# A change to a kernel

A Trainium2 kernel in raw Bass. Each change is traced through the code before it is run; then its result is given, and at the end why.

## The inputs

From the reference program:

~~~python
kernel_name = 'mk_conv_seq_d2_conv_nhwc512_r2_66afb5'
~~~

The reference program's inputs, by name, type and shape:

~~~text
x: float32 [2, 32, 32, 256]
L0_conv_gamma: float32 [256]
L0_conv_beta: float32 [256]
L0_conv_wq: float32 [256, 256]
L0_conv_bq: float32 [256]
L0_conv_wk: float32 [256, 256]
L0_conv_bk: float32 [256]
L0_conv_wv: float32 [256, 256]
L0_conv_bv: float32 [256]
L0_conv_wp: float32 [256, 256]
L0_conv_bp: float32 [256]
L1_conv_gn_gamma: float32 [256]
L1_conv_gn_beta: float32 [256]
L1_conv_wq: float32 [256, 256]
L1_conv_bq: float32 [256]
L1_conv_wk: float32 [256, 256]
L1_conv_bk: float32 [256]
L1_conv_wv: float32 [256, 256]
L1_conv_bv: float32 [256]
L1_conv_wo: float32 [256, 256]
L1_conv_bo: float32 [256]
~~~

## The kernel

This version passes the check below. Parts that the changes do not touch are left out, as marked.

~~~python
from contextlib import ExitStack
import concourse.bass as bass
from concourse import mybir
F32 = mybir.dt.float32
F32R = mybir.dt.float32r
ALU = mybir.AluOpType
ACT = mybir.ActivationFunctionType
AX_X = mybir.AxisListType.X
P = 128
GROUPS = 32
EPS = (1e-5, 1e-6)
BANK = 512
VECTORS = ("gamma", "beta", "bv", "bq", "bk", "bp")
WIDE = VECTORS[3:]
def two_attention_layers(nc, x, layers, vectors, out):
    IMAGES, N, C = x.shape
    LAYERS = len(layers)
    UNITS = IMAGES * LAYERS
    KC = C // P
    NB = N // P
    HALVES = N // BANK
    CHUNKS = UNITS * HALVES
    QB = BANK // P
    SQ = 32
    BLOCKS = BANK // SQ
    QUARTERS = P // SQ
    BY_PE = 1
    BY_KEYS = 5
    W_COPIES = 2 * QUARTERS
    PER_GROUP = C // GROUPS
    WX = C + 2
    VX = 2 * C + 2
    SCALE = C ** -0.5
    NV = len(VECTORS)
    NR = NB // 2
    TQ = KC * HALVES
    RING = 7
    TILES = 12
    MOVED = 16 * QUARTERS * KC
    P_TILES = 16
    assert C == 256 and N == 1024 and IMAGES == 2 and LAYERS == 2
    x_rows = x.rearrange("b (k p) c -> b p k c", k=NB)
    vectors_of_layer = vectors.rearrange("(a l v) c -> a l v c", a=1, v=NV)
    out_rows = out.rearrange("b (k p) c -> b p k c", k=NB)
    def tile_of(c, kb):
        return (c * NB + kb) % TILES
    def exp_of(c, kb):
        return (c * NB + kb) % P_TILES
# ... lines 49 to 72 left out
    between = nc.dram_tensor("between", [IMAGES, N, C], F32, kind="Internal").ap()
    with ExitStack() as ctx:
        def sb(name, shape, dt=F32, stack=ctx):
            return stack.enter_context(nc.sbuf_tensor(name, shape, dt))
        def ps(name):
            return ctx.enter_context(nc.psum_tensor(name, [P, BANK], F32))
        def sem(name):
            return ctx.enter_context(nc.semaphore(name))
        ident = sb("ident", [P, P])
        group_mean = sb("group_mean", [P, P])
        minus_half = sb("minus_half", [P, KC])
        xnat = sb("xnat", [P, IMAGES, NB, C])
        vec_cols = sb("vec_cols", [P, KC, LAYERS * NV])
        A_hi = sb("A_hi", [P, LAYERS, KC, C], F32R)
        A_lo = sb("A_lo", [P, LAYERS, KC, C], F32R)
        Wx_hi = sb("Wx_hi", [P, LAYERS, KC, WX], F32R)
        Wx_lo = sb("Wx_lo", [P, LAYERS, KC, WX], F32R)
        U0, D0, NATT = 0, KC, KC + 1
        att = sb("att", [P, LAYERS, NATT])
        eps = sb("eps", [P, LAYERS])
        out_bias = sb("out_bias", [P, LAYERS, C])
        moved = sb("moved", [P, KC, NB, QUARTERS, SQ])
        xraw = sb("xraw", [P, KC, N])
        xn_hi = sb("xn_hi", [P, KC, N], F32R)
        xn_lo = sb("xn_lo", [P, KC, N], F32R)
        t_hi = sb("t_hi", [P, KC, N], F32R)
        t_lo = sb("t_lo", [P, KC, N], F32R)
        V = [sb(f"V{i}", [P, NB, VX], F32R) for i in range(2)]
        w_row = sb("w_row", [P, NB])
        R = sb("R", [P, BANK])
        neg_max = sb("neg_max", [P, QB])
        neg_less = sb("neg_less", [P, QB])
        neg_shift = sb("neg_shift", [P, QB])
        folded = sb("folded", [P, 2, BLOCKS])
        w_query = sb("w_query", [2 * SQ, HALVES, BLOCKS])
        spread = sb("spread", [P, BLOCKS])
        S = sb("S", [P, TILES, BANK])
        row_inv = sb("row_inv", [P, 2])
        bn = sb("bn", [P, KC, NR, 6])
        mv = sb("mv", [P, KC, 2])
        gmean = sb("gmean", [P, KC])
# ... lines 114 to 124 left out
        with ExitStack() as early:
# ... lines 126 to 128 left out
            wide = sb("wide", [P, LAYERS, len(WIDE), C], stack=early)
            wqT = sb("wqT", [P, LAYERS, KC, C], stack=early)
            wkT_bk = sb("wkT_bk", [P, LAYERS, KC, C + 1], stack=early)
            wvT = sb("wvT", [P, LAYERS, KC, C], stack=early)
            products = sb("products", [P, LAYERS, NATT, C], stack=early)
        P_hi = sb("P_hi", [P, P_TILES, BANK], F32R)
        P_lo = sb("P_lo", [P, P_TILES, BANK], F32R)
        ring = [ps(f"ring{i}") for i in range(RING)]
        X = ps("X")
        def bank_of(*tile):
            return ring[ring_place[tile] % RING]
        ld_x = [[sem(f"ld_x{b}_{r}") for r in range(NR)] for b in range(IMAGES)]
        ld_w = {(l, k): sem(f"ld_{k}{l}") for l in range(LAYERS) for k in ("wq", "wk", "wv", "wp")}
        st_x = [[sem(f"st_x{b}_{r}") for r in range(NR)] for b in range(IMAGES)]
        mv_x = {(v, r): sem(f"mv_x{v}_{r}") for v in range(1, UNITS) for r in range(NR)}
        ld_vec = sem("ld_vec")
        ld_wide = [sem(f"ld_wide{l}") for l in range(LAYERS)]
        stored = sem("stored")
        po_const = sem("po_const")
        po_bk = sem("po_bk")
        po_resid = sem("po_resid")
        po_r0 = sem("po_r0")
        po_P = sem("po_P")
        po_w = sem("po_w")
        po_xl = sem("po_xl")
        pe_vec = sem("pe_vec")
        pe_wT = sem("pe_wT")
        pe_A = sem("pe_A")
        pe_Wx = sem("pe_Wx")
        pe_ob = sem("pe_ob")
        pe_xT = sem("pe_xT")
        pe_gm = sem("pe_gm")
        pe_gv = sem("pe_gv")
        pe_t = sem("pe_t")
        pe_V = sem("pe_V")
        pe_S = sem("pe_S")
        pe_R = sem("pe_R")
        pe_M = sem("pe_M")
        pe_O = sem("pe_O")
        ac_wT = sem("ac_wT")
        ac_A = sem("ac_A")
        ac_Wx = sem("ac_Wx")
        ac_xT = sem("ac_xT")
        ac_xn = sem("ac_xn")
        ac_xh = sem("ac_xh")
        ac_t = sem("ac_t")
        ac_V = sem("ac_V")
        ac_S = sem("ac_S")
        ac_P = sem("ac_P")
        dv_ones = sem("dv_ones")
        dv_const = sem("dv_const")
        dv_vec = sem("dv_vec")
        dv_A = sem("dv_A")
        dv_Wx = sem("dv_Wx")
        dv_ob = sem("dv_ob")
        dv_att = sem("dv_att")
        dv_turn = sem("dv_turn")
        dv_bn = sem("dv_bn")
        dv_stat = sem("dv_stat")
        dv_xn = sem("dv_xn")
        dv_xl = sem("dv_xl")
        dv_t = sem("dv_t")
        dv_V = sem("dv_V")
        dv_R = sem("dv_R")
        dv_max = sem("dv_max")
        dv_fold = sem("dv_fold")
        dv_X = sem("dv_X")
        dv_shift = sem("dv_shift")
        dv_D = sem("dv_D")
        dv_inv = sem("dv_inv")
        dv_O = sem("dv_O")
        def mean_bank(v):
            return ring[RING - 1][:, C:C + KC] if v == 0 else bank_of("M", v)[:, 0:KC]
        def variance_bank(v):
            return ring[RING - 1][:, C:C + KC] if v == 0 else bank_of("G", v)[:, 0:KC]
        AGGR, DEV, DEV2, VARC, VARE, R0SQ, RERR, RSTD, GAIN, GMUL, SHIFT = range(1, 12)
        STAT = SHIFT
        def count_R(c, kb):
            return c * (NB - 1) + kb
        def wait_for_x_low(engine, v, quarters):
            if v < IMAGES:
                engine.wait_ge(dv_xl, v * TQ + quarters)
            else:
                engine.wait_ge(po_xl, (v - IMAGES) * TQ + quarters)
        block = ctx.enter_context(nc.Block())
        @block.sync
        def _(sp):
            def load_image(b):
                for r in range(NR):
                    sp.dma_start(xnat[:, b, 2 * r:2 * r + 2, :], x_rows[b, :, 2 * r:2 * r + 2, :]
                                 ).then_inc(ld_x[b][r], 16)
            def load_weights(l, names):
                for name in names:
                    sp.dma_start(w_raw[l, name][:], layers[l][name].rearrange("(k p) d -> p k d", p=P)
                                 ).then_inc(ld_w[l, name], 16)
            def load_wide(l):
                at = VECTORS.index(WIDE[0])
                sp.dma_start(wide[:, l], vectors_of_layer[:, l, at:at + len(WIDE), :].to_broadcast([P, len(WIDE), C])
                             ).then_inc(ld_wide[l], 16)
            load_weights(0, ("wq", "wk"))
            load_image(0)
# ... lines 230 to 234 left out
            def load_moved(v, r, n=1):
                source = x[v] if v < IMAGES else between[v - IMAGES]
                pieces = source.rearrange("(t j) (k a c) -> k a j t c", j=SQ, k=KC, c=SQ)
                place = moved[:, :, :, :, :].rearrange("p k i g c -> p k (i g) c")
                tokens = slice(2 * QUARTERS * r, 2 * QUARTERS * (r + n))
                for k in range(KC):
                    for a in range(QUARTERS):
                        sp.dma_start(place[a * SQ:(a + 1) * SQ, k, tokens, :], pieces[k, a, :, tokens, :]
                                     ).then_inc(mv_x[v, r], 16)
            load_moved(1, 0, NR)
            load_image(1)
            for b in range(IMAGES):
                for r, n in ((0, 2), (2, 1), (3, 1)):
                    for i in range(2 * r, 2 * (r + n)):
                        sp.wait_ge(dv_O, b * NB + i + 1)
                        sp.dma_start(between[b, i * P:(i + 1) * P, :], xnat[:, b, i, :]).then_inc(st_x[b][i // 2], 16)
                    sp.wait_ge(dv_turn, b * NR + r + n)
                    for s in range(r, r + n):
                        sp.wait_ge(st_x[b][s], 32)
# ... lines 254 to 260 left out
        def _(pool):
            nc.gpsimd.memset(ident[:], 1.0).then_inc(po_const, 1)
            nc.gpsimd.memset(group_mean[:], 1.0 / PER_GROUP).then_inc(po_const, 1)
            pool.wait_ge(po_const, 2)
# ... lines 265 to 274 left out
            def power(v):
                pool.wait_ge(dv_stat, v * STAT + VARE)
                nc.gpsimd.tensor_tensor(r0[:], var_e[:], minus_half[:], ALU.pow).then_inc(po_r0, 1)
            def residual(u, i):
                if u == 0:
                    pool.wait_ge(pe_xT, i // 2 + 1)
                elif u < IMAGES:
                    pool.wait_ge(ld_x[u][i // 2], 16)
                else:
                    pool.wait_ge(st_x[u - IMAGES][i // 2], 32)
                rows = xnat[:, u % IMAGES, i, :]
                nc.gpsimd.tensor_tensor(rows, rows, out_bias[:, u // IMAGES, :], ALU.add).then_inc(po_resid, 1)
            def p_low(c, kb):
                pool.wait_ge(ac_P, c * NB + kb + 1)
                nc.gpsimd.tensor_tensor(P_lo[:, exp_of(c, kb), :], S[:, tile_of(c, kb), :],
                                        P_hi[:, exp_of(c, kb), :].bitcast(F32), ALU.subtract).then_inc(po_P, 1)
# ... lines 291 to 304 left out
            def x_low(v, q):
                h, k = divmod(q, KC)
                cols = slice(h * BANK, (h + 1) * BANK)
                pool.wait_ge(ac_xh, v * TQ + q + 1)
                nc.gpsimd.tensor_tensor(xn_lo[:, k, cols], xraw[:, k, cols], xn_hi[:, k, cols].bitcast(F32),
                                        ALU.subtract).then_inc(po_xl, 1)
# ... lines 311 to 315 left out
            power(0)
            pool.wait_ge(dv_ob, 1)
            for u in range(UNITS):
                for i in range(NB):
# ... lines 320 to 332 left out
        def _(act):
            act.dma_start(vec_rows[:], vectors).then_inc(ld_vec, 16)
            def raw_rows(r, bank):
                act.wait_ge(pe_xT, r + 1)
                nc.scalar.copy(xraw[:, :, 2 * r * P:2 * (r + 1) * P], bank[:, :].rearrange("p (k n) -> p k n", k=KC)
                               ).then_inc(ac_xT, 1)
            def weight_transposed(l, n):
                bank, dst = ((ring[4], wqT[:, l]), (ring[5], wkT_bk[:, l, :, 0:C]), (X, wvT[:, l]))[n]
                act.wait_ge(pe_wT, 3 * l + n + 1)
                nc.scalar.copy(dst, bank[:, :].rearrange("p (k c) -> p k c", k=KC)).then_inc(ac_wT, 1)
            def A_high(l, k):
                bank = ring[4 * l + k]
                act.wait_ge(pe_A, KC * l + k + 1)
                nc.scalar.activation(A_hi[:, l, k, :], bank[:, 0:C], ACT.Identity, scale=SCALE)
                nc.scalar.activation(Wx_hi[:, l, k, C:C + 1], bank[:, C:C + 1], ACT.Identity, scale=SCALE
                                     ).then_inc(ac_A, 1)
            def Wx_high(l, k):
                bank = ring[2 + k][:, 0:C] if l == 0 else X[:, k * C:(k + 1) * C]
                act.wait_ge(pe_Wx, KC * l + (k + 1 if l == 0 else KC))
                nc.scalar.copy(Wx_hi[:, l, k, 0:C], bank).then_inc(ac_Wx, 1)
            def normalise(v, q):
                h, k = divmod(q, KC)
                act.wait_ge(dv_stat, v * STAT + SHIFT)
                cols = slice(h * BANK, (h + 1) * BANK)
                nc.scalar.activation(xraw[:, k, cols], xraw[:, k, cols], ACT.Identity, bias=shift[:, k:k + 1],
                                     scale=gain[:, k:k + 1]).then_inc(ac_xn, 1)
            def xn_high(v, q):
                h, k = divmod(q, KC)
                if v:
                    act.wait_ge(pe_S, v * 2 * NB)
                if v:
                    act.wait_ge(ac_xn, (v - 1) * TQ + q + 1)
                else:
                    act.wait_ge(dv_xn, q + 1)
                cols = slice(h * BANK, (h + 1) * BANK)
                nc.scalar.copy(xn_hi[:, k, cols], xraw[:, k, cols]).then_inc(ac_xh, 1)
            weight_transposed(0, 0)
            weight_transposed(0, 1)
            for r in range(NR):
                raw_rows(r, ring[2 + r % 2])
                if r == 1:
                    A_high(0, 0)
            A_high(0, 1)
            weight_transposed(0, 2)
            weight_transposed(1, 0)
            Wx_high(0, 0)
            Wx_high(0, 1)
            weight_transposed(1, 1)
            weight_transposed(1, 2)
            xn_high(0, 0)
            xn_high(0, 1)
            for k in range(KC):
                A_high(1, k)
            xn_high(0, 2)
            xn_high(0, 3)
            def t_high(u, h, k):
                act.wait_ge(pe_t, u * TQ + h * KC + k + 1)
                nc.scalar.activation(t_hi[:, k, h * BANK:(h + 1) * BANK], bank_of("t", u, h, k)[:], ACT.Identity,
                                     bias=att[:, u // IMAGES, U0 + k:U0 + k + 1]).then_inc(ac_t, 1)
            def v_high(u, m):
                if u >= 2:
                    act.wait_ge(pe_O, 2 * (u - 1) * QB)
                act.wait_ge(pe_V, u * NB + m + 1)
                nc.scalar.copy(V[u % 2][:, m, 0:C], bank_of("V", u, m)[:, 0:C]).then_inc(ac_V, 1)
            def score_copy(c, kb):
                if c * NB + kb >= TILES:
                    act.wait_ge(po_P, c * NB + kb - TILES + 1)
                act.wait_ge(pe_S, c * NB + kb + 1)
                nc.scalar.copy(S[:, tile_of(c, kb), :], bank_of("S", c, kb)[:]).then_inc(ac_S, 1)
            def exponentials(c, kb):
                if c > 1:
                    act.wait_ge(pe_O, (c - 1) * QB)
                act.wait_ge(dv_D, c * NB + kb + 1)
                tile = tile_of(c, kb)
                nc.scalar.activation(P_hi[:, exp_of(c, kb), :], S[:, tile, :], ACT.Exp)
                nc.scalar.activation(S[:, tile, :], S[:, tile, :], ACT.Exp).then_inc(ac_P, 1)
# ... lines 409 to 467 left out
        def _(dve):
# ... lines 469 to 472 left out
            for l in range(LAYERS):
                nc.vector.memset(eps[:, l:l + 1], EPS[l])
                for wx in (Wx_hi, Wx_lo):
                    last = nc.vector.memset(wx[:, l, :, C + 1:WX].bitcast(F32), 0.0)
            last.then_inc(dv_const, 1)
            dve.wait_ge(dv_const, 1)
            def statistics_of(v, r):
                if v == 0:
                    dve.wait_ge(ac_xT, r + 1)
                else:
                    if v > 1:
                        wait_for_x_low(dve, v - 1, TQ)
                    dve.wait_ge(mv_x[v, 0 if v == 1 or r == 1 else r], MOVED)
                    nc.vector.transpose(xraw[:, :, 2 * r * P:2 * (r + 1) * P],
                                        moved[:, :, 2 * r:2 * r + 2].rearrange("p k i g c -> p k (i g c)")
                                        ).then_inc(dv_turn, 1)
                    dve.wait_ge(dv_turn, (v - 1) * NR + r + 1)
                for k in range(KC):
                    last = nc.vector.bn_stats(bn[:, k, r, :], xraw[:, k, 2 * r * P:2 * (r + 1) * P])
                last.then_inc(dv_bn, 1)
            def A_low(l, k):
                bank = ring[4 * l + k]
                dve.wait_ge(ac_A, KC * l + k + 1)
                nc.vector.scalar_tensor_tensor(A_lo[:, l, k, :], bank[:, 0:C], SCALE,
                                               A_hi[:, l, k, :].bitcast(F32), ALU.mult, ALU.subtract)
                nc.vector.scalar_tensor_tensor(Wx_lo[:, l, k, C:C + 1], bank[:, C:C + 1], SCALE,
                                               Wx_hi[:, l, k, C:C + 1].bitcast(F32), ALU.mult, ALU.subtract
                                               ).then_inc(dv_A, 1)
            def Wx_low(l, k):
                bank = ring[2 + k][:, 0:C] if l == 0 else X[:, k * C:(k + 1) * C]
                dve.wait_ge(ac_Wx, KC * l + (k + 1 if l == 0 else KC))
                nc.vector.tensor_tensor(Wx_lo[:, l, k, 0:C], bank, Wx_hi[:, l, k, 0:C].bitcast(F32), ALU.subtract
                                        ).then_inc(dv_Wx, 1)
            def attention_vector(l, n):
                bq, bk = (wide[:, l, WIDE.index(name), :] for name in ("bq", "bk"))
                dve.wait_ge(ld_wide[l], 16)
                nc.vector.tensor_tensor_reduce(out=products[:, l, n, :], in0=w_raw[l, "wk"][:, n, :] if n < KC else bk,
                                               in1=bq, scale=SCALE, scalar=0.0, op0=ALU.mult, op1=ALU.add,
                                               accum_out=att[:, l, n:n + 1]).then_inc(dv_att, 1)
            def output_bias(l):
                dve.wait_ge(ld_wide[l], 16)
                dve.wait_ge(pe_ob, LAYERS)
                nc.vector.tensor_tensor(out_bias[:, l, :], ring[RING - 1][:, l * C:(l + 1) * C], wide[:, l, WIDE.index("bp"), :],
                                        ALU.add).then_inc(dv_ob, 1)
            def channel_statistics(v):
                dve.wait_ge(dv_bn, v * NR + NR)
                for k in range(KC):
                    last = nc.vector.bn_aggr(mv[:, k, :], bn[:, k, :, :].rearrange("p b s -> p (b s)"))
                last.then_inc(dv_stat, 1)
            def group_deviation(v):
                at = v * STAT
                dve.wait_ge(pe_gm, v + 1)
                nc.vector.tensor_copy(gmean[:], mean_bank(v))
                dve.wait_ge(dv_stat, at + AGGR)
                nc.vector.tensor_tensor(dev[:], mv[:, :, 0], mean_bank(v), ALU.subtract).then_inc(dv_stat, 1)
                dve.wait_ge(dv_stat, at + DEV)
                nc.vector.tensor_tensor(dev2[:], dev[:], dev[:], ALU.mult).then_inc(dv_stat, 1)
                dve.wait_ge(dv_stat, at + DEV2)
                nc.vector.tensor_tensor(var_c[:], dev2[:], mv[:, :, 1], ALU.add).then_inc(dv_stat, 1)
            def variance(v):
                dve.wait_ge(pe_gv, v + 1)
                nc.vector.tensor_scalar(var_e[:], variance_bank(v), eps[:, v // IMAGES:v // IMAGES + 1], None, ALU.add
                                        ).then_inc(dv_stat, 1)
            def affine_map(v):
                at = v * STAT
                gamma, beta = (vec_cols[:, :, (v // IMAGES) * NV + n] for n in range(2))
                dve.wait_ge(po_r0, v + 1)
                nc.vector.tensor_tensor(r0sq[:], r0[:], r0[:], ALU.mult).then_inc(dv_stat, 1)
                dve.wait_ge(dv_stat, at + R0SQ)
                nc.vector.scalar_tensor_tensor(r_err[:], r0sq[:], -0.5, var_e[:], ALU.mult, ALU.mult
                                               ).then_inc(dv_stat, 1)
                dve.wait_ge(dv_stat, at + RERR)
                nc.vector.scalar_tensor_tensor(rstd[:], r_err[:], 1.5, r0[:], ALU.add, ALU.mult).then_inc(dv_stat, 1)
                dve.wait_ge(dv_stat, at + RSTD)
                nc.vector.tensor_tensor(gain[:], rstd[:], gamma, ALU.mult).then_inc(dv_stat, 1)
                dve.wait_ge(dv_stat, at + GAIN)
                nc.vector.tensor_tensor(gain_mean[:], gain[:], gmean[:], ALU.mult).then_inc(dv_stat, 1)
                dve.wait_ge(dv_stat, at + GMUL)
                nc.vector.tensor_tensor(shift[:], beta, gain_mean[:], ALU.subtract).then_inc(dv_stat, 1)
            def normalise(v, quarters=range(TQ)):
                dve.wait_ge(dv_stat, v * STAT + SHIFT)
                for q in quarters:
                    h, k = divmod(q, KC)
                    cols = slice(h * BANK, (h + 1) * BANK)
                    nc.vector.tensor_scalar(xraw[:, k, cols], xraw[:, k, cols], gain[:, k:k + 1], shift[:, k:k + 1],
                                            ALU.mult, ALU.add).then_inc(dv_xn, 1)
            def xn_low(v, q):
                h, k = divmod(q, KC)
                cols = slice(h * BANK, (h + 1) * BANK)
                dve.wait_ge(ac_xh, v * TQ + q + 1)
                nc.vector.tensor_tensor(xn_lo[:, k, cols], xraw[:, k, cols], xn_hi[:, k, cols].bitcast(F32),
                                        ALU.subtract).then_inc(dv_xl, 1)
            dve.wait_ge(pe_vec, 1)
            nc.vector.tensor_copy(vec_cols[:], X[:, 0:KC * LAYERS * NV].rearrange("p (k r) -> p k r", k=KC)
                                  ).then_inc(dv_vec, 1)
            for r in range(NR):
                statistics_of(0, r)
            channel_statistics(0)
            group_deviation(0)
            A_low(0, 0)
            variance(0)
            A_low(0, 1)
            affine_map(0)
            normalise(0, range(0, 2))
            xn_low(0, 0)
            xn_low(0, 1)
            attention_vector(0, 0)
            attention_vector(0, 1)
            normalise(0, range(2, 4))
            for k in range(KC):
                Wx_low(0, k)
            xn_low(0, 2)
            xn_low(0, 3)
            def t_low(u, h, k):
                dve.wait_ge(ac_t, u * TQ + h * KC + k + 1)
                cols = slice(h * BANK, (h + 1) * BANK)
                nc.vector.scalar_tensor_tensor(t_lo[:, k, cols], bank_of("t", u, h, k)[:],
                                               att[:, u // IMAGES, U0 + k:U0 + k + 1],
                                               t_hi[:, k, cols].bitcast(F32), ALU.add, ALU.subtract).then_inc(dv_t, 1)
            def v_low(u, m):
                bank = bank_of("V", u, m)
                dve.wait_ge(ac_V, u * NB + m + 1)
                nc.vector.tensor_tensor(V[u % 2][:, m, C + 2:VX], bank[:, 0:C], V[u % 2][:, m, 0:C].bitcast(F32),
                                        ALU.subtract)
                nc.vector.tensor_scalar(w_row[:, m:m + 1], bank[:, C:C + 1], att[:, u // IMAGES, D0:D0 + 1], None,
                                        ALU.add).then_inc(dv_V, 1)
            def running_max(c, kb):
                dve.wait_ge(ac_S, c * NB + kb + 1)
                if kb > 1:
                    dve.wait_ge(dv_R, count_R(c, kb - 1))
                earlier = R[:] if kb > 1 else S[:, tile_of(c, 0), :]
                nc.vector.tensor_tensor(R[:], bank_of("S", c, kb)[:], earlier, ALU.max).then_inc(dv_R, 1)
            def query_maxima(c):
                dve.wait_ge(pe_R, c + 1)
                nc.vector.tensor_reduce(neg_max[:], X[:, :].rearrange("p (j n) -> p j n", j=QB), AX_X, ALU.max,
                                        negate=True).then_inc(dv_max, 1)
            def query_shift(c):
                dve.wait_ge(dv_V, c // 2 * NB + (c % 2 + 1) * QB)
                w = w_row[:, (c % 2) * QB:(c % 2 + 1) * QB]
                dve.wait_ge(dv_max, c + 1)
                nc.vector.tensor_tensor(neg_less[:], neg_max[:], w, ALU.subtract).then_inc(dv_shift, 1)
                dve.wait_ge(dv_shift, 2 * c + 1)
                nc.vector.tensor_tensor(neg_shift[:], neg_less[:], w, ALU.add).then_inc(dv_shift, 1)
            def maxima_to_all(c, meanwhile=lambda: None):
                half, quarter, n = 2 * SQ, SQ, c - BY_PE
# ... lines 618 to 640 left out
                nc.vector.tensor_tensor(spread[0:half, :], at[3][0:half], w, ALU.add)
                nc.vector.tensor_tensor(spread[half:P, :], at[3][0:half], w, ALU.add).then_inc(dv_X, 1)
                dve.wait_ge(dv_X, 2 * n + 1)
                nc.vector.transpose(X[:], spread[:, :, None].to_broadcast([P, BLOCKS, SQ])).then_inc(dv_X, 1)
            def shifted(c, kb):
                if c < BY_PE:
                    dve.wait_ge(pe_M, c + 1)
                else:
                    dve.wait_ge(dv_X, 2 * (c - BY_PE) + 2)
                tile = S[:, tile_of(c, kb), :]
                nc.vector.tensor_tensor(tile, X[:], tile, ALU.add).then_inc(dv_D, 1)
            def output(c, j):
                n, bank = c * QB + j, bank_of("O", c, j)
                inv = row_inv[:, n % 2:n % 2 + 1]
                dve.wait_ge(pe_O, n + 1)
                nc.vector.reciprocal(inv, bank[:, C:C + 1]).then_inc(dv_inv, 1)
                dve.wait_ge(po_resid, n + 1)
                dve.wait_ge(dv_inv, n + 1)
                rows = xnat[:, (c // 2) % IMAGES, (c % 2) * QB + j, :]
                nc.vector.scalar_tensor_tensor(rows, bank[:, 0:C], inv, rows, ALU.mult, ALU.add).then_inc(dv_O, 1)
            for k in range(KC):
                t_low(0, 0, k)
            for k in range(KC):
                A_low(1, k)
            attention_vector(0, 2)
            for k in range(KC):
                t_low(0, 1, k)
            for l in range(LAYERS):
                output_bias(l)
            for k in range(KC):
                Wx_low(1, k)
            statistics_of(1, 0)
            for kb in range(1, NB):
                running_max(0, kb)
                if kb >= NR:
                    if kb > NR:
                        attention_vector(1, kb - NR - 1)
                else:
                    statistics_of(1, kb)
                if kb == NR:
                    channel_statistics(1)
            group_deviation(1)
            for m in range(QB):
                v_low(0, m)
# ... lines 685 to 736 left out
                def statistics_again():
                    if more:
                        variance(u + 1)
                        affine_map(u + 1)
# ... lines 741 to 778 left out
        def _(pe):
            def transpose_weight(l, n):
                name, bank = (("wq", ring[4]), ("wk", ring[5]), ("wv", X))[n]
                pe.wait_ge(ld_w[l, name], 16)
                if l:
                    pe.wait_ge(ac_wT, n + 1)
                elif name == "wv":
                    pe.wait_ge(dv_vec, 1)
                for kd in range(KC):
                    for kc in range(KC):
                        last = nc.tensor.transpose(bank[:, kd * C + kc * P:kd * C + (kc + 1) * P],
                                                   w_raw[l, name][:, kc, kd * P:(kd + 1) * P], ident[:])
                last.then_inc(pe_wT, 1)
            def A_product(l, mc):
                bank = ring[4 * l + mc]
                pe.wait_ge(ac_wT, 3 * l + 2)
                pe.wait_ge(po_bk, l + 1)
                for kd in range(KC):
                    last = nc.tensor.matmul(bank[:, 0:C + 1], wqT[:, l, kd, mc * P:(mc + 1) * P],
                                            wkT_bk[:, l, kd, :], start=(kd == 0), stop=(kd == KC - 1))
                last.then_inc(pe_A, 1)
            def Wx_product(l, mc):
                pe.wait_ge(ac_wT, 3 * l + 3)
                pe.wait_ge(ld_w[l, "wp"], 16)
                bank = ring[2 + mc][:, 0:C] if l == 0 else X[:, mc * C:(mc + 1) * C]
                for kd in range(KC):
                    last = nc.tensor.matmul(bank, wvT[:, l, kd, mc * P:(mc + 1) * P],
                                            w_raw[l, "wp"][:, kd, :], start=(kd == 0), stop=(kd == KC - 1))
                last.then_inc(pe_Wx, 1)
            def output_bias(l):
                pe.wait_ge(ld_w[l, "wp"], 16)
                r = l * NV + VECTORS.index("bv")
                for kd in range(KC):
                    last = nc.tensor.matmul(ring[RING - 1][:, l * C:(l + 1) * C], vec_cols[:, kd, r:r + 1].to_broadcast([P, P]),
                                            w_raw[l, "wp"][:, kd, :], start=(kd == 0), stop=(kd == KC - 1))
                last.then_inc(pe_ob, 1)
            def transpose_rows(bank, r):
                for k in range(KC):
                    for i in range(2):
                        last = nc.tensor.transpose(bank[:, (2 * k + i) * P:(2 * k + i + 1) * P],
                                                   xnat[:, 0, 2 * r + i, k * P:(k + 1) * P], ident[:])
                last.then_inc(pe_xT, 1)
            def wait_for_bank(*tile):
                n = ring_place[tile] - RING
                if n < 0:
                    if tile[0] == "S":
                        pe.wait_ge(dv_A, LAYERS * KC)
                    if ring_place[tile] == RING - 1:
                        pe.wait_ge(dv_ob, LAYERS)
                    return
                kind, *at = ring_order[n]
                if kind == "t":
                    pe.wait_ge(dv_t, at[0] * TQ + at[1] * KC + at[2] + 1)
                elif kind == "M":
                    pe.wait_ge(dv_stat, at[0] * STAT + DEV)
                elif kind == "G":
                    pe.wait_ge(dv_stat, at[0] * STAT + VARE)
                elif kind == "V":
                    pe.wait_ge(dv_V, at[0] * NB + at[1] + 1)
                elif kind == "O":
                    pe.wait_ge(dv_O, at[0] * QB + at[1] + 1)
                elif at[1] == 0:
                    pe.wait_ge(ac_S, at[0] * NB + 1)
                else:
                    pe.wait_ge(dv_R, count_R(*at))
            def mean_of_groups(v):
                if v == 0:
                    pe.wait_ge(ac_xT, NR)
                else:
                    wait_for_bank("M", v)
                pe.wait_ge(dv_stat, v * STAT + AGGR)
                nc.tensor.matmul(mean_bank(v), group_mean[:], mv[:, :, 0], start=True, stop=True).then_inc(pe_gm, 1)
            def variance_of_groups(v):
                if v:
                    wait_for_bank("G", v)
                pe.wait_ge(dv_stat, v * STAT + VARC)
                nc.tensor.matmul(variance_bank(v), group_mean[:], var_c[:], start=True, stop=True).then_inc(pe_gv, 1)
            def keep_running(n):
                for _ in range(n):
                    nc.tensor.matmul(ring[RING - 1][:, 0:P], R[:, 0:P], R[:, 0:P], start=True, stop=True)
            pe.wait_ge(dv_ones, 1)
            keep_running(6)
            pe.wait_ge(po_const, 5)
            transpose_weight(0, 0)
            pe.wait_ge(ld_vec, 16)
            for k in range(KC):
                last = nc.tensor.transpose(X[:, k * LAYERS * NV:(k + 1) * LAYERS * NV],
                                           vec_rows[:, k * P:(k + 1) * P], ident[0:LAYERS * NV, 0:LAYERS * NV])
            last.then_inc(pe_vec, 1)
            transpose_weight(0, 1)
            for r in range(NR):
                pe.wait_ge(ld_x[0][r], 16)
                if r >= 2:
                    pe.wait_ge(ac_xT, r - 1)
                transpose_rows(ring[2 + r % 2], r)
                if r < KC:
                    A_product(0, r)
            transpose_weight(0, 2)
            output_bias(0)
            transpose_weight(1, 0)
            mean_of_groups(0)
            Wx_product(0, 0)
            variance_of_groups(0)
            Wx_product(0, 1)
            transpose_weight(1, 1)
            transpose_weight(1, 2)
            pe.wait_ge(dv_stat, VARE)
            output_bias(1)
            for mc in range(KC):
                A_product(1, mc)
            Wx_product(1, 0)
            def t_product(u, h, k):
                l = u // IMAGES
                if k == 0:
                    wait_for_x_low(pe, u, (h + 1) * KC)
                if u == 0:
                    if h == 0:
                        pe.wait_ge(dv_A, KC)
                    else:
                        pe.wait_ge(dv_Wx, KC)
                wait_for_bank("t", u, h, k)
                bank = bank_of("t", u, h, k)
                cols = slice(h * BANK, (h + 1) * BANK)
                mine = slice(k * P, (k + 1) * P)
                for kc in range(KC):
                    nc.tensor.matmul(bank[:], A_lo[:, l, kc, mine], xn_hi[:, kc, cols], start=(kc == 0), stop=False)
                    nc.tensor.matmul(bank[:], A_hi[:, l, kc, mine], xn_lo[:, kc, cols], start=False, stop=False)
                    last = nc.tensor.matmul(bank[:], A_hi[:, l, kc, mine], xn_hi[:, kc, cols],
                                            start=False, stop=(kc == KC - 1))
                last.then_inc(pe_t, 1)
            def values(u, m):
                l = u // IMAGES
                wait_for_bank("V", u, m)
                wait_for_x_low(pe, u, (m // QB + 1) * KC)
                bank = bank_of("V", u, m)[:, 0:WX]
                rows = slice(m * P, (m + 1) * P)
                for kc in range(KC):
                    nc.tensor.matmul(bank, xn_lo[:, kc, rows], Wx_hi[:, l, kc, :], start=(kc == 0), stop=False)
                    nc.tensor.matmul(bank, xn_hi[:, kc, rows], Wx_lo[:, l, kc, :], start=False, stop=False)
                    last = nc.tensor.matmul(bank, xn_hi[:, kc, rows], Wx_hi[:, l, kc, :],
                                            start=False, stop=(kc == KC - 1))
                last.then_inc(pe_V, 1)
            def scores(c, kb):
                u, h = divmod(c, 2)
                pe.wait_ge(dv_t, u * TQ + (h + 1) * KC)
                wait_for_bank("S", c, kb)
                bank = bank_of("S", c, kb)
                keys = slice(kb * P, (kb + 1) * P)
                cols = slice(h * BANK, (h + 1) * BANK)
                for kc in range(KC):
                    nc.tensor.matmul(bank[:], xn_lo[:, kc, keys], t_hi[:, kc, cols], start=(kc == 0), stop=False)
                    nc.tensor.matmul(bank[:], xn_hi[:, kc, keys], t_lo[:, kc, cols], start=False, stop=False)
                    last = nc.tensor.matmul(bank[:], xn_hi[:, kc, keys], t_hi[:, kc, cols],
                                            start=False, stop=(kc == KC - 1))
                last.then_inc(pe_S, 1)
            def maxima_by_query(c):
                pe.wait_ge(dv_R, count_R(c, NB - 1))
                if c:
                    pe.wait_ge(dv_D, c * NB)
                else:
                    pe.wait_ge(dv_Wx, LAYERS * KC)
                for j in range(QB):
                    last = nc.tensor.transpose(X[:, j * P:(j + 1) * P], R[:, j * P:(j + 1) * P], ident[:])
                last.then_inc(pe_R, 1)
            def shift_to_all(c):
                pe.wait_ge(dv_shift, 2 * c + 2)
                for j in range(QB):
                    last = nc.tensor.transpose(X[:, j * P:(j + 1) * P], neg_shift[:, j:j + 1].to_broadcast([P, P]),
                                               ident[:])
                last.then_inc(pe_M, 1)
            def attend(c, j, kb):
                v, tile, mine = V[(c // 2) % 2], exp_of(c, kb), slice(j * P, (j + 1) * P)
                bank = bank_of("O", c, j)
                nc.tensor.matmul(bank[:, 0:C + 2], P_hi[:, tile, mine], v[:, kb, 0:C + 2], start=(kb == 0), stop=False)
                nc.tensor.matmul(bank[:, 0:C], P_hi[:, tile, mine], v[:, kb, C + 2:VX], start=False, stop=False)
                last = nc.tensor.matmul(bank[:, 0:C + 2], P_lo[:, tile, mine], v[:, kb, 0:C + 2],
                                        start=False, stop=(kb == NB - 1))
                if kb == NB - 1:
                    last.then_inc(pe_O, 1)
            def attention(c, behind, statistics=False):
                pe.wait_ge(po_P, (c + 1) * NB)
                for j in range(QB):
                    wait_for_bank("O", c, j)
                    for kb in range(NB):
                        attend(c, j, kb)
                        if statistics and (j, kb) == (0, 6):
                            mean_of_groups(c // 2 + 1)
                        if statistics and (j, kb) == (1, 2):
                            variance_of_groups(c // 2 + 1)
                    if j in behind:
                        behind[j]()
            def attention_by_keys(c, kb):
                pe.wait_ge(po_P, c * NB + kb + 1)
                for j in range(QB):
                    if kb == 0:
                        wait_for_bank("O", c, j)
                    attend(c, j, kb)
            for h in range(HALVES):
                for k in range(KC):
                    t_product(0, h, k)
            Wx_product(1, 1)
            for kb in range(NB):
                scores(0, kb)
            for m in range(NB):
                values(0, m)
                if m == 0:
                    mean_of_groups(1)
                if m == 2:
                    maxima_by_query(0)
                if m == 3:
                    variance_of_groups(1)
                if m == 5:
                    shift_to_all(0)
            for kb in range(NB):
                scores(1, kb)
            for kb in range(NB):
                attention_by_keys(0, kb)
            for k in range(KC):
                t_product(1, 0, k)
            for u in range(1, UNITS):
                before, first, second = 2 * u - 1, 2 * u, 2 * u + 1
                more = u < UNITS - 1
                def second_half():
                    for k in range(KC):
                        t_product(u, 1, k)
                def next_first_half():
                    if more:
                        for k in range(KC):
                            t_product(u + 1, 0, k)
# ... lines 1008 to 1026 left out
def kernel(**inputs):
# ... lines 1028 to 1033 left out
    def dram(name, a):
        a = _np.ascontiguousarray(a)
        arrays[f"in_{name}"] = a
        return nc.dram_tensor(f"in_{name}", a.shape, _mybir.dt.from_np(a.dtype), kind="ExternalInput").ap()
# ... lines 1038 to 1040 left out
    out = nc.dram_tensor("out_0", inputs["x"].shape, _mybir.dt.float32, kind="ExternalOutput").ap()
# ... lines 1042 to 1046 left out
~~~

## The check

Each version is built for the chip and then run in the instruction-level simulator with its race detector on. The run must end, and the outputs must be finite and agree with the reference within bounds. A version can fail by a data race, a semaphore race, a deadlock, NaN or inf, wrong values, a read of memory that it has not written, or a refusal by the build. The simulator fills memory that was never written with NaN and refuses most reads of bytes that still belong to an earlier tile. The race detector takes semaphore waits and drains, with what follows from them, as order. Queue order serves between TensorE's matmuls and transposes, except in the row-tile case below; on another engine it does not order a compute instruction's write after an earlier compute instruction's read, whatever the distance. It also counts as data races, when nothing orders them, two engines on one PSUM bank and 32-partition quadrant, reads included; two matmuls from different row tiles of one tiling mode into one bank and quadrant; and two Pool instructions in which different Q7 cores both read or both write the same 16 partitions, the cores being counted from each operand's start partition. A wait on an engine's compute instruction covers its earlier compute instructions. Most reads of SBUF or PSUM bytes last written under another tensor's name are refused, padding included.

## Change 1, to the kernel above

~~~diff
--- before.py
+++ after.py
@@ -11,7 +11,7 @@
 EPS = (1e-5, 1e-6)
 BANK = 512
 VECTORS = ("gamma", "beta", "bv", "bq", "bk", "bp")
-WIDE = VECTORS[3:]
+WIDE = VECTORS[3:5]
 def two_attention_layers(nc, x, layers, vectors, out):
     IMAGES, N, C = x.shape
     LAYERS = len(layers)
@@ -90,6 +90,7 @@
         U0, D0, NATT = 0, KC, KC + 1
         att = sb("att", [P, LAYERS, NATT])
         eps = sb("eps", [P, LAYERS])
+        bias_col = sb("bias_col", [P, LAYERS, KC])
         out_bias = sb("out_bias", [P, LAYERS, C])
         moved = sb("moved", [P, KC, NB, QUARTERS, SQ])
         xraw = sb("xraw", [P, KC, N])
@@ -156,6 +157,7 @@
         pe_A = sem("pe_A")
         pe_Wx = sem("pe_Wx")
         pe_ob = sem("pe_ob")
+        pe_oa = sem("pe_oa")
         pe_xT = sem("pe_xT")
         pe_gm = sem("pe_gm")
         pe_gv = sem("pe_gv")
@@ -180,6 +182,7 @@
         dv_vec = sem("dv_vec")
         dv_A = sem("dv_A")
         dv_Wx = sem("dv_Wx")
+        dv_oc = sem("dv_oc")
         dv_ob = sem("dv_ob")
         dv_att = sem("dv_att")
         dv_turn = sem("dv_turn")
@@ -197,6 +200,8 @@
         dv_D = sem("dv_D")
         dv_inv = sem("dv_inv")
         dv_O = sem("dv_O")
+        def bias_bank(l):
+            return ring[RING - 1][:, (l + 1) * KC:(l + 2) * KC]
         def mean_bank(v):
             return ring[RING - 1][:, C:C + KC] if v == 0 else bank_of("M", v)[:, 0:KC]
         def variance_bank(v):
@@ -370,14 +375,14 @@
             weight_transposed(0, 1)
             for r in range(NR):
                 raw_rows(r, ring[2 + r % 2])
-                if r == 1:
+                if r == 2:
                     A_high(0, 0)
             A_high(0, 1)
             weight_transposed(0, 2)
             weight_transposed(1, 0)
+            weight_transposed(1, 1)
             Wx_high(0, 0)
             Wx_high(0, 1)
-            weight_transposed(1, 1)
             weight_transposed(1, 2)
             xn_high(0, 0)
             xn_high(0, 1)
@@ -509,11 +514,15 @@
                 nc.vector.tensor_tensor_reduce(out=products[:, l, n, :], in0=w_raw[l, "wk"][:, n, :] if n < KC else bk,
                                                in1=bq, scale=SCALE, scalar=0.0, op0=ALU.mult, op1=ALU.add,
                                                accum_out=att[:, l, n:n + 1]).then_inc(dv_att, 1)
-            def output_bias(l):
-                dve.wait_ge(ld_wide[l], 16)
+            def bias_columns():
                 dve.wait_ge(pe_ob, LAYERS)
-                nc.vector.tensor_tensor(out_bias[:, l, :], ring[RING - 1][:, l * C:(l + 1) * C], wide[:, l, WIDE.index("bp"), :],
-                                        ALU.add).then_inc(dv_ob, 1)
+                for l in range(LAYERS):
+                    nc.vector.tensor_tensor(bias_col[:, l, :], bias_bank(l), vec_cols[:, :, l * NV + VECTORS.index("bp")],
+                                            ALU.add).then_inc(dv_oc, 1)
+            def output_biases():
+                dve.wait_ge(pe_oa, 1)
+                nc.vector.tensor_copy(out_bias[:, :, :], ring[RING - 1][:, :].rearrange("p (l c) -> p l c", l=LAYERS)
+                                      ).then_inc(dv_ob, 1)
             def channel_statistics(v):
                 dve.wait_ge(dv_bn, v * NR + NR)
                 for k in range(KC):
@@ -574,13 +583,14 @@
             A_low(0, 1)
             affine_map(0)
             normalise(0, range(0, 2))
+            Wx_low(0, 0)
             xn_low(0, 0)
             xn_low(0, 1)
             attention_vector(0, 0)
             attention_vector(0, 1)
             normalise(0, range(2, 4))
-            for k in range(KC):
-                Wx_low(0, k)
+            bias_columns()
+            Wx_low(0, 1)
             xn_low(0, 2)
             xn_low(0, 3)
             def t_low(u, h, k):
@@ -665,8 +675,7 @@
             attention_vector(0, 2)
             for k in range(KC):
                 t_low(0, 1, k)
-            for l in range(LAYERS):
-                output_bias(l)
+            output_biases()
             for k in range(KC):
                 Wx_low(1, k)
             statistics_of(1, 0)
@@ -807,11 +816,21 @@
                 last.then_inc(pe_Wx, 1)
             def output_bias(l):
                 pe.wait_ge(ld_w[l, "wp"], 16)
+                if l:
+                    pe.wait_ge(dv_stat, VARE)
                 r = l * NV + VECTORS.index("bv")
-                for kd in range(KC):
-                    last = nc.tensor.matmul(ring[RING - 1][:, l * C:(l + 1) * C], vec_cols[:, kd, r:r + 1].to_broadcast([P, P]),
-                                            w_raw[l, "wp"][:, kd, :], start=(kd == 0), stop=(kd == KC - 1))
+                for k in range(KC):
+                    for kd in range(KC):
+                        last = nc.tensor.matmul(bias_bank(l)[:, k:k + 1], w_raw[l, "wp"][:, kd, k * P:(k + 1) * P],
+                                                vec_cols[:, kd, r:r + 1], start=(kd == 0), stop=(kd == KC - 1))
                 last.then_inc(pe_ob, 1)
+            def output_biases_to_all():
+                pe.wait_ge(dv_oc, LAYERS)
+                for l in range(LAYERS):
+                    for k in range(KC):
+                        last = nc.tensor.transpose(ring[RING - 1][:, l * C + k * P:l * C + (k + 1) * P],
+                                                   bias_col[:, l, k:k + 1].to_broadcast([P, P]), ident[:])
+                last.then_inc(pe_oa, 1)
             def transpose_rows(bank, r):
                 for k in range(KC):
                     for i in range(2):
@@ -824,7 +843,7 @@
                     if tile[0] == "S":
                         pe.wait_ge(dv_A, LAYERS * KC)
                     if ring_place[tile] == RING - 1:
-                        pe.wait_ge(dv_ob, LAYERS)
+                        pe.wait_ge(dv_ob, 1)
                     return
                 kind, *at = ring_order[n]
                 if kind == "t":
@@ -871,26 +890,24 @@
                 if r >= 2:
                     pe.wait_ge(ac_xT, r - 1)
                 transpose_rows(ring[2 + r % 2], r)
-                if r < KC:
-                    A_product(0, r)
+                if r == 0:
+                    A_product(0, 0)
+            A_product(0, 1)
             transpose_weight(0, 2)
             output_bias(0)
+            mean_of_groups(0)
             transpose_weight(1, 0)
-            mean_of_groups(0)
-            Wx_product(0, 0)
+            transpose_weight(1, 1)
             variance_of_groups(0)
-            Wx_product(0, 1)
-            transpose_weight(1, 1)
+            for mc in range(KC):
+                Wx_product(0, mc)
             transpose_weight(1, 2)
-            pe.wait_ge(dv_stat, VARE)
             output_bias(1)
             for mc in range(KC):
                 A_product(1, mc)
             Wx_product(1, 0)
             def t_product(u, h, k):
                 l = u // IMAGES
-                if k == 0:
-                    wait_for_x_low(pe, u, (h + 1) * KC)
                 if u == 0:
                     if h == 0:
                         pe.wait_ge(dv_A, KC)
@@ -901,6 +918,8 @@
                 cols = slice(h * BANK, (h + 1) * BANK)
                 mine = slice(k * P, (k + 1) * P)
                 for kc in range(KC):
+                    if k == 0:
+                        wait_for_x_low(pe, u, h * KC + kc + 1)
                     nc.tensor.matmul(bank[:], A_lo[:, l, kc, mine], xn_hi[:, kc, cols], start=(kc == 0), stop=False)
                     nc.tensor.matmul(bank[:], A_hi[:, l, kc, mine], xn_lo[:, kc, cols], start=False, stop=False)
                     last = nc.tensor.matmul(bank[:], A_hi[:, l, kc, mine], xn_hi[:, kc, cols],
@@ -973,10 +992,12 @@
                     if kb == 0:
                         wait_for_bank("O", c, j)
                     attend(c, j, kb)
-            for h in range(HALVES):
-                for k in range(KC):
-                    t_product(0, h, k)
+            for k in range(KC):
+                t_product(0, 0, k)
             Wx_product(1, 1)
+            for k in range(KC):
+                t_product(0, 1, k)
+            output_biases_to_all()
             for kb in range(NB):
                 scores(0, kb)
             for m in range(NB):
~~~

### Trace

**Step 1. Hunks.**
1. `WIDE` becomes ("bq", "bk"), so `wide` becomes [128,2,2,256].
2. New `bias_col` [128,2,2], semaphores `pe_oa` and `dv_oc`, and `bias_bank(l)`: ring[6] columns 2:4 and 4:6.
3. ACT: `A_high(0, 0)` moves after `raw_rows(2)`; `weight_transposed(1, 1)` moves before `Wx_high(0, *)`.
4. DVE: `output_bias` is replaced by `bias_columns` (two `dv_oc`) and `output_biases` (one `dv_ob`); `Wx_low(0, 0)` moves earlier.
5. PE: `output_bias` gives columns; `output_biases_to_all` is new; the `dv_ob` wait in `wait_for_bank` drops to 1.
6. PE preamble reordered; the x-low wait of `t_product` moves inside the `kc` loop; `Wx_product(1, 1)` moves between the two halves of t.

**Step 2. `wide` narrowed.** `at` is 3, so `load_wide` takes rows 3:5, which are bq and bk. `attention_vector` indexes 0 and 1 under its own `ld_wide[l]` wait. The printed code's only use of bp through `wide` is removed; bp now comes from `vec_cols[:, :, l * NV + 5]`.

**Step 3. Space.** Large tensors per partition: xnat 16384, moved 8192, xraw 8192, xn 16384, t 16384, V 32896, S 24576, R 2048, P 65536, A 8192, Wx 8256, out_bias 2048, ident and group_mean 1024: 210112 bytes. The small printed ones, rounded to 32 bytes with `bias_col`, are near 960; lines 114 to 124 are left out, and eleven two-column helpers there would add about 352. That makes about 211424 of about 212,800. The addition is 16 to 32 bytes. The early tensors lie under P_hi and P_lo and shrink. No shortage shows, though the left-out lines keep the total from being exact.

**Step 4. Does the new column matmul compute the bias?** Stationary `w_raw[l, "wp"][:, kd, k * P:(k + 1) * P]` is [128,128] and moving `vec_cols[:, kd, r:r + 1]` is [128,1]. Output row m is the sum over kd and p of wp[kd·128+p, k·128+m]·bv[kd·128+p]: channel k·128+m of bv·wp. For l=0 the columns are 2 and 3, for l=1 they are 4 and 5. Each column runs kd=0 with start, then kd=1. The next start clears the bank's bits but not its data, as the Trainium skill's PSUM page states, and the earlier column is already finished. Sums survive.

**Step 5. Are its inputs ready?** `vec_cols` is written with `dv_vec`; `transpose_weight(0, 2)` waits `dv_vec` 1 before `output_bias(0)` on the same queue. wp is waited by `ld_w[l, "wp"]`. The DVE read of `vec_cols` in `bias_columns` comes after `pe_ob` 2, which follows PE's wait on `dv_vec`, so the same-engine read-after-write is ordered too. Its tensor_tensor has one PSUM input and one SBUF input, [128,2] each: legal.

**Step 6. Bank ring[6], in order.** keep_running and output_bias(0) write with nobody reading. `mean_of_groups(0)` writes 256:258 after `ac_xT` 4 and `dv_stat` 1. DVE reads them after `pe_gm` 1. `variance_of_groups(0)` waits VARC = 4, past both mean reads. DVE reads the variance after `pe_gv` 1. Could output_bias(1) meet that read? `if l: pe.wait_ge(dv_stat, VARE)` waits 5, which that read increments. `bias_columns` reads at `pe_ob` 2; the next ring[6] write is the broadcast, behind `dv_oc` 2. Columns 2:6 are untouched by the statistics' columns. Every PE and DVE access to the bank is separated by a wait.

**Step 7. The broadcast.** `bias_col[:, l, k:k + 1].to_broadcast([P, P])` transposed through ident gives out[m,n] = bias_col[n], at columns l·256+k·128+n. Four transposes cover all 512 columns. `output_biases` waits `pe_oa` 1 and copies the [128,2,256] view into `out_bias`. Both layers are complete at one increment.

**Step 8. Does anyone still need `dv_ob` 2?** `wait_for_bank` asks 1, and Pool's printed wait asks 1. Lines 320 to 332 are left out, as are later ACT lines; no printed wait asks for 2. With one increment covering both layers, Pool's u=2 reads are ordered as well.

**Step 9. Preamble banks on PE.** transpose_weight(1,0) and (1,1) write ring[4] and ring[5] after `ac_wT` 1 and 2, when ACT's reads are done. `Wx_product(0, mc)` writes ring[2] and ring[3] after `mean_of_groups(0)` waited `ac_xT` 4, past `raw_rows(2)` and `raw_rows(3)`. transpose_weight(1,2) writes X after `ac_wT` 3. `A_product(1, mc)` waits `ac_wT` 5, and Wx_product(1,0) waits 6. Wx_product(1,1) starts in X columns 256:512, while `Wx_high(1, k)` waits `pe_Wx` 4, so ACT does not read X during it.

**Step 10. Can the new order lock?** ACT: raw_rows(2) needs `pe_xT` 3; PE's r=2 needs `ac_xT` 1 and r=3 needs 2, both before ACT's A_high. `weight_transposed(1, 1)` needs `pe_wT` 5, issued before `variance_of_groups(0)`. DVE's A_low(0,0) precedes variance(0) and needs A_high(0,0) only. `Wx_low(0, 0)` needs `ac_Wx` 1, hence `pe_Wx` 1, which needs VARC, already given. xn_low(0,0) needs xn_high(0,0), behind `pe_wT` 6, which PE reaches without later DVE work. `bias_columns` needs output_bias(1), whose VARE came earlier. xn_low(0,2) needs A_high(1,*), behind `pe_A` 4, again free of later DVE work. t(0,1,*) needs `dv_Wx` 2 and `dv_xl` 4, both before t_low. `output_biases` needs the broadcast, which needs `dv_oc` 2, issued earlier. No cycle appears.

**Step 11. x-low waits.** For u=0, h=0: kc=0 waits `dv_xl` 1 and kc=1 waits 2, each matching the quarter read. For h=1 they are 3 and 4. For u=1 they are 5, 6, 7, 8. For u=2, `po_xl` 1 to 4; x_low's `ac_xh` count rises with q. k=1 follows k=0 on the queue. Does t_high lose its order on `att`? ACT passed `dv_xn` 3, whose normalise follows attention_vector(0,0) and (0,1) on DVE. That still holds.

**Step 12. Reuse of ring banks by t and S.** The order table is left out, but the special S wait on `dv_A` agrees with t in 0 to 3 and S from ring[4]. t(0,0,*) waits `dv_A` 2 for rings 0 and 1; t(0,1,*) waits `dv_Wx` 2 for rings 2 and 3, covering the moved `Wx_low(0, 0)`. The tile at place 6 waits `dv_ob` 1, after DVE's copy out of ring[6]. P_hi's overlay is still behind `dv_D`, past DVE's last early reads; `pe_M` and `dv_Wx` put PE's there too.

**Step 13. Forecast.** No fault was found in the printed lines. The riskiest access is the broadcast into ring[6] over the column sums, closed by `pe.wait_ge(dv_oc, LAYERS)`; the copy out of it is closed by `pe.wait_ge(dv_ob, 1)`. The version should pass, with a small remaining doubt over left-out waits on `dv_ob`.

Verdict before the run: it passes the check (chance of passing: 90 in 100).

### Result

The version passed the check. It also gave the right result on a Trainium2 chip.

## Why change 1 passed

A near version failed with a data race:

~~~text
PsumBankConflict: PSUM bank conflict (core 0): Activation READ(ring3) and the earlier PE WRITE(ring3) both use PSUM bank 3, partitions 0-31, and nothing orders them: the earlier instruction is PE instruction #66 and engine Activation is only synchronized with PE instructions through #58.
Prior Instruction I-2238 :  PE Matmult out=[dt.float32@ring3_set+259:[[512, 128], [1, 1]]] in=[dt.float32@vec_cols_set+20:[[24, 128], [1, 1]], dt.float32@w_wp1_set+384:[[512, 128], [1, 128]]] start_tensor_calc=False stop_tensor_calc=True tile_size=(128, 128) tile_position=(0, 0)  update:S[pe_ob]++1
[cut]
~~~

From that version to this one:

~~~diff
--- before.py
+++ after.py
@@ -202,5 +202,5 @@
         dv_O = sem("dv_O")
         def bias_bank(l):
-            return ring[3][:, C + l * KC:C + (l + 1) * KC]
+            return ring[RING - 1][:, (l + 1) * KC:(l + 2) * KC]
         def mean_bank(v):
             return ring[RING - 1][:, C:C + KC] if v == 0 else bank_of("M", v)[:, 0:KC]
@@ -817,5 +817,6 @@
             def output_bias(l):
                 pe.wait_ge(ld_w[l, "wp"], 16)
-                pe.wait_ge(ac_xT, NR)
+                if l:
+                    pe.wait_ge(dv_stat, VARE)
                 r = l * NV + VECTORS.index("bv")
                 for k in range(KC):
@@ -826,5 +827,4 @@
             def output_biases_to_all():
                 pe.wait_ge(dv_oc, LAYERS)
-                pe.wait_ge(dv_stat, VARE)
                 for l in range(LAYERS):
                     for k in range(KC):
@@ -914,5 +914,4 @@
                     else:
                         pe.wait_ge(dv_Wx, KC)
-                        pe.wait_ge(dv_oc, LAYERS)
                 wait_for_bank("t", u, h, k)
                 bank = bank_of("t", u, h, k)
~~~

The riskiest move is where the bias columns land. `bias_bank(l)` puts them in `ring[RING - 1]`, columns 2 to 5, a bank that no printed preamble ACT instruction reads. Its DVE readers are ordered. `variance_of_groups(0)` waits VARC, past both mean reads. `if l: pe.wait_ge(dv_stat, VARE)` holds `output_bias(1)` until DVE has read the variance, since that read makes the increment. `bias_columns` waits `pe_ob` 2, and the broadcast waits `dv_oc` 2.

The near version put the columns in `ring[3][:, C + l * KC:...]`. Its message names a PE write at `ring3_set+259`, which is 256 + 2 + 1 (l=1, k=1), with `vec_cols_set+20` = 12 + 8, hence kd=1: the last matmul of `output_bias(1)`. The ACT reader is not named; likely it is `Wx_high(0, 1)`, which reads ring[3] after `pe_Wx` 2. PE issues `output_bias(1)` after that product with no wait for the read; `ac_xT` covers only `raw_rows`. Disjoint columns do not help. The PSUM skill page gives the rule: two engines on one bank and quadrant at once collide, whatever the address, reads included. The message reports the same conflict.

The trace in hindsight. Step 6 decided it: it followed the PE writes and DVE reads of ring[6] up to the broadcast and found the VARE wait that keeps `output_bias(1)` off the variance read. Step 4 correctly used the clearing of bits, not data, for successive columns in one bank. Steps 3, 8 and 12 rested partly on left-out lines: the helper tensors, Pool's later waits, and the ring order table, inferred from the `dv_A` wait. The pass settles those doubts for the simulator: the build fits, no unseen wait asks for a second `dv_ob`, and the bank order holds. The correct result on the chip is a separate observation.

To carry over. When small matmul results move into a spare corner of a PSUM bank, list every other engine's access to that bank and quadrant, whatever its columns, and find the wait that orders each against the new write.
